# Scratch stores of the gathered embedding rows moved from the GpSimd queue to the Sync queue, with one completion semaphore

A Trainium2 kernel in raw Bass, reviewed for correctness before it was run.

## The reference

~~~python
import numpy as np
import jax
import jax.numpy as jnp
def _softmax(x, axis=-1):
    return jax.nn.softmax(x, axis=axis)
def _gelu(x):
    return jax.nn.gelu(x, approximate=True)
def _silu(x):
    return jax.nn.silu(x)
def _sigmoid(x):
    return jax.nn.sigmoid(x)
def _layernorm(x, axis=-1, eps=1e-05):
    m = jnp.mean(x, axis=axis, keepdims=True)
    v = jnp.var(x, axis=axis, keepdims=True)
    return (x - m) / jnp.sqrt(v + eps)
def _scatter_add(tgt, idx, src, axis=0):
    return tgt.at[idx].add(src)
def _segment_sum(src, seg, n):
    return jax.ops.segment_sum(src, seg, n)
kernel_name = 'mk_dlrm_tower_d1_rec_r8_64d8f0'
def setup_inputs(seed: int=0):
    np.random.seed(seed)
    _w = jnp.asarray
    def _rec_inputs():
        import jax
        import jax.numpy as jnp
        _tk = jax.random.key(seed)
        dense_ctx = jax.random.normal(jax.random.fold_in(_tk, 190), (512, 16), jnp.float32)
        ids = jnp.stack([jax.random.randint(jax.random.fold_in(_tk, 200 + f), (512,), 0, v, jnp.int32) for f, v in enumerate([125000, 1250, 1000, 1000, 1000, 1250, 12500, 1000, 1250, 12500, 1250, 125000, 1000, 1000, 1000, 1250, 1250, 125000, 125000, 125000, 12500, 1000, 125000, 1250, 125000, 125000, 125000, 12500, 12500, 125000, 125000, 1000, 1000, 12500, 125000, 125000, 125000, 1000, 1250])], axis=1)
        tbl_0 = 0.05 * jax.random.normal(jax.random.fold_in(_tk, 500 + 0), (125000, 16), jnp.float32)
        tbl_1 = 0.05 * jax.random.normal(jax.random.fold_in(_tk, 500 + 1), (1250, 16), jnp.float32)
        tbl_2 = 0.05 * jax.random.normal(jax.random.fold_in(_tk, 500 + 2), (1000, 16), jnp.float32)
        tbl_3 = 0.05 * jax.random.normal(jax.random.fold_in(_tk, 500 + 3), (1000, 16), jnp.float32)
        tbl_4 = 0.05 * jax.random.normal(jax.random.fold_in(_tk, 500 + 4), (1000, 16), jnp.float32)
        tbl_5 = 0.05 * jax.random.normal(jax.random.fold_in(_tk, 500 + 5), (1250, 16), jnp.float32)
        tbl_6 = 0.05 * jax.random.normal(jax.random.fold_in(_tk, 500 + 6), (12500, 16), jnp.float32)
        tbl_7 = 0.05 * jax.random.normal(jax.random.fold_in(_tk, 500 + 7), (1000, 16), jnp.float32)
        tbl_8 = 0.05 * jax.random.normal(jax.random.fold_in(_tk, 500 + 8), (1250, 16), jnp.float32)
        tbl_9 = 0.05 * jax.random.normal(jax.random.fold_in(_tk, 500 + 9), (12500, 16), jnp.float32)
        tbl_10 = 0.05 * jax.random.normal(jax.random.fold_in(_tk, 500 + 10), (1250, 16), jnp.float32)
        tbl_11 = 0.05 * jax.random.normal(jax.random.fold_in(_tk, 500 + 11), (125000, 16), jnp.float32)
        tbl_12 = 0.05 * jax.random.normal(jax.random.fold_in(_tk, 500 + 12), (1000, 16), jnp.float32)
        tbl_13 = 0.05 * jax.random.normal(jax.random.fold_in(_tk, 500 + 13), (1000, 16), jnp.float32)
        tbl_14 = 0.05 * jax.random.normal(jax.random.fold_in(_tk, 500 + 14), (1000, 16), jnp.float32)
        tbl_15 = 0.05 * jax.random.normal(jax.random.fold_in(_tk, 500 + 15), (1250, 16), jnp.float32)
        tbl_16 = 0.05 * jax.random.normal(jax.random.fold_in(_tk, 500 + 16), (1250, 16), jnp.float32)
        tbl_17 = 0.05 * jax.random.normal(jax.random.fold_in(_tk, 500 + 17), (125000, 16), jnp.float32)
        tbl_18 = 0.05 * jax.random.normal(jax.random.fold_in(_tk, 500 + 18), (125000, 16), jnp.float32)
        tbl_19 = 0.05 * jax.random.normal(jax.random.fold_in(_tk, 500 + 19), (125000, 16), jnp.float32)
        tbl_20 = 0.05 * jax.random.normal(jax.random.fold_in(_tk, 500 + 20), (12500, 16), jnp.float32)
        tbl_21 = 0.05 * jax.random.normal(jax.random.fold_in(_tk, 500 + 21), (1000, 16), jnp.float32)
        tbl_22 = 0.05 * jax.random.normal(jax.random.fold_in(_tk, 500 + 22), (125000, 16), jnp.float32)
        tbl_23 = 0.05 * jax.random.normal(jax.random.fold_in(_tk, 500 + 23), (1250, 16), jnp.float32)
        tbl_24 = 0.05 * jax.random.normal(jax.random.fold_in(_tk, 500 + 24), (125000, 16), jnp.float32)
        tbl_25 = 0.05 * jax.random.normal(jax.random.fold_in(_tk, 500 + 25), (125000, 16), jnp.float32)
        tbl_26 = 0.05 * jax.random.normal(jax.random.fold_in(_tk, 500 + 26), (125000, 16), jnp.float32)
        tbl_27 = 0.05 * jax.random.normal(jax.random.fold_in(_tk, 500 + 27), (12500, 16), jnp.float32)
        tbl_28 = 0.05 * jax.random.normal(jax.random.fold_in(_tk, 500 + 28), (12500, 16), jnp.float32)
        tbl_29 = 0.05 * jax.random.normal(jax.random.fold_in(_tk, 500 + 29), (125000, 16), jnp.float32)
        tbl_30 = 0.05 * jax.random.normal(jax.random.fold_in(_tk, 500 + 30), (125000, 16), jnp.float32)
        tbl_31 = 0.05 * jax.random.normal(jax.random.fold_in(_tk, 500 + 31), (1000, 16), jnp.float32)
        tbl_32 = 0.05 * jax.random.normal(jax.random.fold_in(_tk, 500 + 32), (1000, 16), jnp.float32)
        tbl_33 = 0.05 * jax.random.normal(jax.random.fold_in(_tk, 500 + 33), (12500, 16), jnp.float32)
        tbl_34 = 0.05 * jax.random.normal(jax.random.fold_in(_tk, 500 + 34), (125000, 16), jnp.float32)
        tbl_35 = 0.05 * jax.random.normal(jax.random.fold_in(_tk, 500 + 35), (125000, 16), jnp.float32)
        tbl_36 = 0.05 * jax.random.normal(jax.random.fold_in(_tk, 500 + 36), (125000, 16), jnp.float32)
        tbl_37 = 0.05 * jax.random.normal(jax.random.fold_in(_tk, 500 + 37), (1000, 16), jnp.float32)
        tbl_38 = 0.05 * jax.random.normal(jax.random.fold_in(_tk, 500 + 38), (1250, 16), jnp.float32)
        _rk = jax.random.fold_in(_tk, 7)
        W_top1 = 0.0606339 * jax.random.normal(jax.random.fold_in(_tk, 801), (272, 512), jnp.float32)
        W_top2 = 0.0441942 * jax.random.normal(jax.random.fold_in(_tk, 802), (512, 256), jnp.float32)
        W_top3 = 0.0625 * jax.random.normal(jax.random.fold_in(_tk, 803), (256, 1), jnp.float32)
        b_top1 = jnp.zeros((512,), jnp.float32)
        b_top2 = jnp.zeros((256,), jnp.float32)
        return (dense_ctx, ids, tbl_0, tbl_1, tbl_2, tbl_3, tbl_4, tbl_5, tbl_6, tbl_7, tbl_8, tbl_9, tbl_10, tbl_11, tbl_12, tbl_13, tbl_14, tbl_15, tbl_16, tbl_17, tbl_18, tbl_19, tbl_20, tbl_21, tbl_22, tbl_23, tbl_24, tbl_25, tbl_26, tbl_27, tbl_28, tbl_29, tbl_30, tbl_31, tbl_32, tbl_33, tbl_34, tbl_35, tbl_36, tbl_37, tbl_38, W_top1, b_top1, W_top2, b_top2, W_top3)
    dense_ctx, ids, tbl_0, tbl_1, tbl_2, tbl_3, tbl_4, tbl_5, tbl_6, tbl_7, tbl_8, tbl_9, tbl_10, tbl_11, tbl_12, tbl_13, tbl_14, tbl_15, tbl_16, tbl_17, tbl_18, tbl_19, tbl_20, tbl_21, tbl_22, tbl_23, tbl_24, tbl_25, tbl_26, tbl_27, tbl_28, tbl_29, tbl_30, tbl_31, tbl_32, tbl_33, tbl_34, tbl_35, tbl_36, tbl_37, tbl_38, W_top1, b_top1, W_top2, b_top2, W_top3 = _rec_inputs()
    def _L0_rec_setup():
        import jax, jax.numpy as jnp
        import numpy as np
        B, F0, D = (256, 39, 16)
        LAYER_SIZES = [128, 128, 128]
        key = jax.random.key(seed)
        ks = jax.random.split(key, 1 + 2 * len(LAYER_SIZES))
        inputs = jax.random.normal(ks[0], (B, F0, D), dtype=jnp.float32)
        out = {'inputs': inputs}
        field_nums = [F0]
        for i, size in enumerate(LAYER_SIZES):
            fk = field_nums[-1]
            fan_in = F0 * fk
            scale = np.sqrt(2.0 / (fan_in + size)).astype(np.float32)
            out[f'w{i}'] = jax.random.normal(ks[1 + 2 * i], (F0, fk, size), dtype=jnp.float32) * scale
            out[f'b{i}'] = jnp.zeros((size,), dtype=jnp.float32)
            field_nums.append(size // 2)
        return out
    _L0_rec_all = _L0_rec_setup()
    _L0_rec_in = {k: v for k, v in _L0_rec_all.items() if k in ('w0', 'w1', 'w2', 'b0', 'b1', 'b2')}
    del _L0_rec_all
    return {'dense_ctx': dense_ctx, 'ids': ids, 'tbl_0': tbl_0, 'tbl_1': tbl_1, 'tbl_2': tbl_2, 'tbl_3': tbl_3, 'tbl_4': tbl_4, 'tbl_5': tbl_5, 'tbl_6': tbl_6, 'tbl_7': tbl_7, 'tbl_8': tbl_8, 'tbl_9': tbl_9, 'tbl_10': tbl_10, 'tbl_11': tbl_11, 'tbl_12': tbl_12, 'tbl_13': tbl_13, 'tbl_14': tbl_14, 'tbl_15': tbl_15, 'tbl_16': tbl_16, 'tbl_17': tbl_17, 'tbl_18': tbl_18, 'tbl_19': tbl_19, 'tbl_20': tbl_20, 'tbl_21': tbl_21, 'tbl_22': tbl_22, 'tbl_23': tbl_23, 'tbl_24': tbl_24, 'tbl_25': tbl_25, 'tbl_26': tbl_26, 'tbl_27': tbl_27, 'tbl_28': tbl_28, 'tbl_29': tbl_29, 'tbl_30': tbl_30, 'tbl_31': tbl_31, 'tbl_32': tbl_32, 'tbl_33': tbl_33, 'tbl_34': tbl_34, 'tbl_35': tbl_35, 'tbl_36': tbl_36, 'tbl_37': tbl_37, 'tbl_38': tbl_38, 'W_top1': W_top1, 'b_top1': b_top1, 'W_top2': W_top2, 'b_top2': b_top2, 'W_top3': W_top3, 'L0_rec_w0': _L0_rec_in['w0'], 'L0_rec_w1': _L0_rec_in['w1'], 'L0_rec_w2': _L0_rec_in['w2'], 'L0_rec_b0': _L0_rec_in['b0'], 'L0_rec_b1': _L0_rec_in['b1'], 'L0_rec_b2': _L0_rec_in['b2']}
def reference(dense_ctx, ids, tbl_0, tbl_1, tbl_2, tbl_3, tbl_4, tbl_5, tbl_6, tbl_7, tbl_8, tbl_9, tbl_10, tbl_11, tbl_12, tbl_13, tbl_14, tbl_15, tbl_16, tbl_17, tbl_18, tbl_19, tbl_20, tbl_21, tbl_22, tbl_23, tbl_24, tbl_25, tbl_26, tbl_27, tbl_28, tbl_29, tbl_30, tbl_31, tbl_32, tbl_33, tbl_34, tbl_35, tbl_36, tbl_37, tbl_38, W_top1, b_top1, W_top2, b_top2, W_top3, L0_rec_w0, L0_rec_w1, L0_rec_w2, L0_rec_b0, L0_rec_b1, L0_rec_b2):
    import jax
    import jax.numpy as jnp
    def _L0_rec_ref(inputs, w0, w1, w2, b0, b1, b2):
        import jax, jax.numpy as jnp
        import numpy as np
        B, F0, D = (256, 39, 16)
        LAYER_SIZES = [128, 128, 128]
        x0 = inputs
        xk = inputs
        params = [(w0, b0), (w1, b1), (w2, b2)]
        n_layers = len(params)
        direct = []
        for idx, (W, b) in enumerate(params):
            z = jnp.einsum('bhd,bkd,hks->bsd', x0, xk, W) + b[None, :, None]
            z = jax.nn.relu(z)
            if idx != n_layers - 1:
                half = z.shape[1] // 2
                xk = z[:, :half, :]
                direct.append(z[:, half:, :])
            else:
                direct.append(z)
        logit = jnp.sum(jnp.concatenate(direct, axis=1), axis=-1)
        return logit
    e = jnp.stack([tbl_0[ids[:, 0]], tbl_1[ids[:, 1]], tbl_2[ids[:, 2]], tbl_3[ids[:, 3]], tbl_4[ids[:, 4]], tbl_5[ids[:, 5]], tbl_6[ids[:, 6]], tbl_7[ids[:, 7]], tbl_8[ids[:, 8]], tbl_9[ids[:, 9]], tbl_10[ids[:, 10]], tbl_11[ids[:, 11]], tbl_12[ids[:, 12]], tbl_13[ids[:, 13]], tbl_14[ids[:, 14]], tbl_15[ids[:, 15]], tbl_16[ids[:, 16]], tbl_17[ids[:, 17]], tbl_18[ids[:, 18]], tbl_19[ids[:, 19]], tbl_20[ids[:, 20]], tbl_21[ids[:, 21]], tbl_22[ids[:, 22]], tbl_23[ids[:, 23]], tbl_24[ids[:, 24]], tbl_25[ids[:, 25]], tbl_26[ids[:, 26]], tbl_27[ids[:, 27]], tbl_28[ids[:, 28]], tbl_29[ids[:, 29]], tbl_30[ids[:, 30]], tbl_31[ids[:, 31]], tbl_32[ids[:, 32]], tbl_33[ids[:, 33]], tbl_34[ids[:, 34]], tbl_35[ids[:, 35]], tbl_36[ids[:, 36]], tbl_37[ids[:, 37]], tbl_38[ids[:, 38]]], axis=1)
    z = _L0_rec_ref(e, L0_rec_w0, L0_rec_w1, L0_rec_w2, L0_rec_b0, L0_rec_b1, L0_rec_b2)
    z = z.reshape(z.shape[0], -1)
    h = jnp.concatenate([z, dense_ctx], axis=1)
    h = jnp.maximum(h @ W_top1 + b_top1, 0.0)
    h = jnp.maximum(h @ W_top2 + b_top2, 0.0)
    y = h @ W_top3
    return y
_drawn_inputs = setup_inputs
def setup_inputs(seed=0):
    import zlib
    import numpy as np
    out = dict(_drawn_inputs(seed))
    spreads = {'b_top1': (0.0, 2.0),
     'b_top2': (0.0, 2.0),
     'L0_rec_b0': (0.0, 0.342),
     'L0_rec_b1': (0.0, 0.547),
     'L0_rec_b2': (0.0, 0.8)}
    factors = {'tbl_0': 8.0,
     'tbl_1': 8.0,
     'tbl_2': 8.0,
     'tbl_3': 8.0,
     'tbl_4': 8.0,
     'tbl_5': 8.0,
     'tbl_6': 8.0,
     'tbl_7': 8.0,
     'tbl_8': 8.0,
     'tbl_9': 8.0,
     'tbl_10': 8.0,
     'tbl_11': 8.0,
     'tbl_12': 8.0,
     'tbl_13': 8.0,
     'tbl_14': 8.0,
     'tbl_15': 8.0,
     'tbl_16': 8.0,
     'tbl_17': 8.0,
     'tbl_18': 8.0,
     'tbl_19': 8.0,
     'tbl_20': 8.0,
     'tbl_21': 8.0,
     'tbl_22': 8.0,
     'tbl_23': 8.0,
     'tbl_24': 8.0,
     'tbl_25': 8.0,
     'tbl_26': 8.0,
     'tbl_27': 8.0,
     'tbl_28': 8.0,
     'tbl_29': 8.0,
     'tbl_30': 8.0,
     'tbl_31': 8.0,
     'tbl_32': 8.0,
     'tbl_33': 8.0,
     'tbl_34': 8.0,
     'tbl_35': 8.0,
     'tbl_36': 8.0,
     'tbl_37': 8.0,
     'tbl_38': 8.0,
     'L0_rec_w0': 8.0,
     'L0_rec_w1': 6.31,
     'L0_rec_w2': 4.648,
     'dense_ctx': 8.0}
    for name, (base, spread) in spreads.items():
        noise = np.random.default_rng([zlib.crc32(name.encode()), seed]).standard_normal(out[name].shape)
        drawn = base * np.exp(spread * noise) if base else spread * noise
        out[name] = jnp.asarray(drawn.astype(out[name].dtype))
    for name, factor in factors.items():
        out[name] = (out[name] * factor).astype(out[name].dtype)
    return out
~~~

## The kernel before

This version passed the check below.

~~~python
from contextlib import ExitStack
import numpy as np
import concourse.bass as bass
from concourse import mybir
F32 = mybir.dt.float32
F32R = mybir.dt.float32r
I32 = mybir.dt.int32
ALU = mybir.AluOpType
ACT = mybir.ActivationFunctionType
AX = mybir.AxisListType
P = 128
BATCH, FIELDS, DIM = 512, 39, 16
VOCABS = [125000, 1250, 1000, 1000, 1000, 1250, 12500, 1000, 1250, 12500, 1250, 125000, 1000, 1000,
          1000, 1250, 1250, 125000, 125000, 125000, 12500, 1000, 125000, 1250, 125000, 125000,
          125000, 12500, 12500, 125000, 125000, 1000, 1000, 12500, 125000, 125000, 125000, 1000, 1250]
LAYER = 128
HALF = LAYER // 2
N = 512
TB = N // DIM
TILES = BATCH // TB
OFFSETS = FIELDS // 2 + 1
OPC = P // FIELDS
ROWS0 = OPC * FIELDS
CHUNKS0 = -(-OFFSETS // OPC)
LAST0 = (OFFSETS - OPC * (CHUNKS0 - 1)) * FIELDS
CHUNKS = -(-FIELDS // 2)
X0_ROWS = FIELDS + OPC * CHUNKS0 - 1
GJ = -(-FIELDS * TB // P)
FULL_GP, REST_GJ = divmod(FIELDS * TB, GJ)
REPEAT_GP = (X0_ROWS - FIELDS) * TB // GJ
assert REPEAT_GP * GJ == (X0_ROWS - FIELDS) * TB
GROUPS0 = [("s", 0, 2), ("p", 4, 2), ("s", 2, 2), ("p", 6, 1)]
GROUPS12 = [("s", 0, 2), ("p", 2, 2), ("s", 4, 2), ("p", 6, 2), ("s", 8, 2), ("s", 10, 2),
            ("s", 12, 2), ("p", 14, 2), ("s", 16, 2), ("p", 18, 2)]
GROUPS = [GROUPS0, GROUPS12, GROUPS12]
QUAD = 4
QUADS = CHUNKS // QUAD
WIDE = 2
def of_kind(kind, layer):
    return [(c, k) for what, c, k in GROUPS[layer] if what == kind]
def up_to(kind, chunks):
    return sum(c + k <= chunks for c, k in of_kind(kind, 1))
def last_kind(q):
    return [kind for kind, c, k in GROUPS[1] if c + k <= QUAD * (q + 1)][-1]
S = [len(of_kind("s", layer)) for layer in range(3)]
PL = [len(of_kind("p", layer)) for layer in range(3)]
S_TILE, P_TILE = sum(S), sum(PL)
SPLIT_RING = 4
PSUM_RING = 2
PLAIN_RING = 5
assert P_TILE % PLAIN_RING == 0
assert 2 * S_TILE % SPLIT_RING == 0 and S_TILE % PSUM_RING == 0
H1, H2 = 512, 256
def build(nc, tables, ids, field_base, w0, w0_mirror, w1, w2, cin_bias, dense, wt1, bt1, wt2, bt2,
          wt3, y):
    x0_dram = nc.dram_tensor("x0_scratch", (TILES, X0_ROWS, N), F32, kind="Internal").ap()
    with ExitStack() as ctx:
        def sb(name, shape, dt=F32):
            return ctx.enter_context(nc.sbuf_tensor(name, shape, dt))
        def sem(name):
            return ctx.enter_context(nc.semaphore(name))
        ids_sb = sb("ids_sb", [P, TILES, GJ], I32)
        base_sb = sb("base_sb", [P, GJ], I32)
        rows_now = sb("rows_now", [P, 2, GJ], I32)
        gathered = sb("gathered", [P, 2, GJ * DIM])
        x0_pairs = sb("x0_pairs", [P, CHUNKS, N])
        x0_shifted = sb("x0_shifted", [P, CHUNKS0, N])
        x0_thrice = sb("x0_thrice", [P, N])
        xk_sb = sb("xk_sb", [P, 2, N])
        direct01 = sb("direct01", [P, N])
        direct2 = sb("direct2", [P, N])
        plain = sb("plain", [P, PLAIN_RING, WIDE, N])
        prod_hi = sb("prod_hi", [P, SPLIT_RING, WIDE, N], F32R)
        prod_lo = sb("prod_lo", [P, SPLIT_RING, WIDE, N], F32R)
        w_sb = [sb("w0_sb", [P, CHUNKS0, LAYER]), sb("w1_sb", [P, CHUNKS, LAYER]), sb("w2_sb", [P, CHUNKS, LAYER])]
        w0m_sb = sb("w0m_sb", [P, CHUNKS0, LAYER])
        w_hi = [sb(f"w{i}_hi", [P, S[i], WIDE, LAYER], F32R) for i in range(3)]
        w_lo = [sb(f"w{i}_lo", [P, S[i], WIDE, LAYER], F32R) for i in range(3)]
        bias = sb("bias", [P, 3])
        logits = sb("logits", [P, 2, BATCH])
        dense_sb = sb("dense_sb", [DIM, BATCH])
        wt1_sb = sb("wt1_sb", [P, 2, H1])
        wt1d_sb = sb("wt1d_sb", [DIM, H1])
        wt2_sb = sb("wt2_sb", [P, H1 // P, H2])
        wt3_sb = sb("wt3_sb", [P, H2 // P])
        bt1_sb = sb("bt1_sb", [P, H1 // P])
        bt2_sb = sb("bt2_sb", [P, H2 // P])
        y_sb = sb("y_sb", [1, BATCH])
        acc = [ctx.enter_context(nc.psum_tensor(f"acc{i}", [P, N], F32)) for i in range(2)]
        xk_ps = [ctx.enter_context(nc.psum_tensor(f"xk_ps{i}", [P, N], F32)) for i in range(2)]
        split = ctx.enter_context(nc.psum_tensor("split", [P, PSUM_RING, WIDE, N], F32))
        h1 = plain[:, 0:2].rearrange("p a b n -> p (a b) n")
        h2 = plain[:, 2]
        acc_h1 = split[:, :].rearrange("p a b n -> p (a b) n")
        acc_h2 = acc
        acc_y = xk_ps[0]
        ids_loaded = sem("ids_loaded")
        w0_loaded, w1_loaded, w2_loaded = sem("w0_loaded"), sem("w1_loaded"), sem("w2_loaded")
        bias_loaded, mlp_loaded = sem("bias_loaded"), sem("mlp_loaded")
        row_numbers = sem("row_numbers")
        rows_in = sem("rows_in")
        x0_stored = [sem(f"x0_stored{i}") for i in range(2)]
        shifted_in = sem("shifted_in")
        quad_in = [sem(f"quad_in{q}") for q in range(QUADS)]
        w0_added = sem("w0_added")
        w_rounded = sem("w_rounded")
        w_split = sem("w_split")
        split_ready, hi_ready, lo_ready, split_used = (
            sem("split_ready"), sem("hi_ready"), sem("lo_ready"), sem("split_used"))
        plain_ready, plain_used = sem("plain_ready"), sem("plain_used")
        acc_read = [sem(f"acc{i}_read") for i in range(3)]
        xk_in_psum = [sem(f"xk{i}_in_psum") for i in range(3)]
        xk_in_sbuf = [None, sem("xk1_in_sbuf"), sem("xk2_in_sbuf")]
        direct01_free, direct2_free = sem("direct01_free"), sem("direct2_free")
        h1_ready, h1_relu, h2_ready, h2_relu = sem("h1_ready"), sem("h1_relu"), sem("h2_ready"), sem("h2_relu")
        y_ready, y_copied, y_stored = sem("y_ready"), sem("y_copied"), sem("y_stored")
        def at(eng, t, per_tile, start=0):
            return start + per_tile * t if isinstance(t, int) else eng.snap(t * per_tile + start)
        def all_tiles(eng, tile):
            tile(0, 0)
            with eng.Fori(0, (TILES - 2) // 2) as turn:
                for i in (1, 2):
                    tile(eng.snap(turn * 2 + i), i % 2)
            tile(TILES - 1, (TILES - 1) % 2)
        def is_last(t):
            return isinstance(t, int) and t == TILES - 1
        def rows_of(layer):
            return ROWS0 if layer == 0 else P
        def over_chunks(xk, k):
            return xk.rearrange("p (o n) -> p o n", o=1).to_broadcast([xk.shape[0], k, N])
        def split_buffer(g, parity):
            return (S[0] + g + parity * S_TILE) % SPLIT_RING
        def psum_buffer(g):
            return (S[0] + g) % PSUM_RING
        def plain_buffer(g):
            return (PL[0] + g) % PLAIN_RING
        SHIFTED_INC = 16 * (OPC + 1)
        QUAD_INC = 16 * 2
        STORED_INC = 16 * 3
        block = ctx.enter_context(nc.Block())
        @block.sync
        def _(sp):
            sp.dma_start(ids_sb[:, :, :], ids.rearrange("t (p j) -> p t j", j=GJ)).then_inc(ids_loaded, 16)
            sp.dma_start(base_sb[:, :], field_base).then_inc(ids_loaded, 16)
            def load_shifted(t):
                a = x0_dram[t, 0]
                sp.dma_start(x0_thrice[0:ROWS0, :],
                             bass.AP(tensor=a.tensor, offset=a.offset, ap=[[0, OPC], [N, FIELDS], [1, N]])
                             ).then_inc(shifted_in, 16)
                for o in range(OPC):
                    sp.dma_start(x0_shifted[o * FIELDS:(o + 1) * FIELDS, :, :],
                                 bass.AP(tensor=a.tensor, offset=a.offset + o * N,
                                         ap=[[N, FIELDS], [OPC * N, CHUNKS0], [1, N]])
                                 ).then_inc(shifted_in, 16)
            def load_quad(t, q):
                c = QUAD * q
                a = x0_dram[t, 0]
                for i in range(2):
                    sp.dma_start(x0_pairs[i * HALF:(i + 1) * HALF, c:c + QUAD, :],
                                 bass.AP(tensor=a.tensor, offset=a.offset + (2 * c + i) * N,
                                         ap=[[0, HALF], [2 * N, QUAD], [1, N]])
                                 ).then_inc(quad_in[q], 16)
            sp.wait_ge(x0_stored[0], STORED_INC)
            load_shifted(0)
            for q in range(QUADS):
                load_quad(0, q)
            sp.wait_ge(split_ready, S[0])
            sp.wait_ge(plain_ready, PL[0])
            sp.wait_ge(x0_stored[1], STORED_INC)
            load_shifted(1)
            def next_quads(t):
                s, p = at(sp, t, S_TILE, S[0]), at(sp, t, P_TILE, PL[0])
                following = at(sp, t, 1, 1)
                for q in range(QUADS):
                    if last_kind(q) == "s":
                        sp.wait_ge(split_used, s + (S[1] + S[0] + up_to("s", QUAD * (q + 1))))
                    else:
                        sp.wait_ge(plain_used, p + (PL[1] + PL[0] + up_to("p", QUAD * (q + 1))))
                    load_quad(following, q)
            with sp.Fori(0, (TILES - 2) // 2) as turn:
                for i in range(2):
                    after_next = sp.snap(turn * 2 + (i + 2))
                    stored = sp.snap(turn * STORED_INC + 2 * STORED_INC)
                    next_quads(sp.snap(turn * 2 + i))
                    sp.wait_ge(x0_stored[i], stored)
                    load_shifted(after_next)
            next_quads(TILES - 2)
        @block.gpsimd
        def _(pool):
            pool.wait_ge(ids_loaded, 32)
            def number_rows(t, odd):
                pool.tensor_tensor(rows_now[:, odd, :],
                                   ids_sb[:, t, :] if isinstance(t, int) else
                                   ids_sb[:, bass.ds(t, 1), :].rearrange("p o j -> p (o j)"),
                                   base_sb[:, :], ALU.add).then_inc(row_numbers, 1)
                pool.wait_ge(row_numbers, 1)
            def gather(odd, j):
                pool.indirect_dma_start(
                    gathered[:, odd, j * DIM:(j + 1) * DIM], None, tables,
                    bass.IndirectOffsetOnAxis(ap=rows_now[:, odd, j:j + 1], axis=0)
                ).then_inc(rows_in, 16)
            def store(t, odd):
                pool.wait_ge(rows_in, at(pool, t, 16 * GJ, 16 * GJ))
                a = x0_dram[t, 0]
                m = GJ * DIM
                for first, parts, width, to in ((0, FULL_GP, m, 0), (FULL_GP, 1, REST_GJ * DIM, FULL_GP * m),
                                                (0, REPEAT_GP, m, FIELDS * N)):
                    pool.dma_start(bass.AP(tensor=a.tensor, offset=a.offset + to, ap=[[m, parts], [1, width]]),
                                   gathered[first:first + parts, odd, 0:width]).then_inc(x0_stored[odd], 16)
            def multiply(layer, i, g, parity):
                c, k = of_kind("p", layer)[i]
                rows = rows_of(layer)
                x0 = x0_shifted if layer == 0 else x0_pairs
                xk = x0_thrice[0:rows, :] if layer == 0 else xk_sb[:, parity, :]
                nc.gpsimd.tensor_tensor(plain[0:rows, plain_buffer(g), 0:k, :], x0[0:rows, c:c + k, :],
                                        over_chunks(xk, k), ALU.mult).then_inc(plain_ready, 1)
            for t in range(2):
                number_rows(t, t)
                pool.sem_clear(row_numbers)
                for j in range(GJ):
                    gather(t, j)
                store(t, t)
            pool.wait_ge(shifted_in, SHIFTED_INC)
            for i in range(PL[0]):
                multiply(0, i, i - PL[0], 0)
            def tile(t, parity):
                p = at(pool, t, P_TILE, PL[0])
                quads = at(pool, t, QUAD_INC, QUAD_INC)
                shifted = at(pool, t, SHIFTED_INC, 2 * SHIFTED_INC)
                ahead = not (isinstance(t, int) and t + 2 >= TILES)
                steps = [(1, i) for i in range(PL[1])]
                if not is_last(t):
                    steps += [(0, i) for i in range(PL[0])]
                steps += [(2, i) for i in range(PL[2])]
                if ahead:
                    pool.wait_ge(x0_stored[parity], stored_before(t))
                    number_rows(t + 2 if isinstance(t, int) else pool.snap(t + 2), parity)
                    pool.sem_clear(row_numbers)
                for n, (layer, i) in enumerate(steps):
                    if layer and not i:
                        pool.wait_ge(xk_in_sbuf[layer], t + 1)
                    if layer == 1:
                        pool.wait_ge(quad_in[of_kind("p", 1)[i][0] // QUAD], quads)
                    if layer == 0 and not i:
                        pool.wait_ge(shifted_in, shifted)
                    if not (isinstance(p, int) and p + n < PLAIN_RING):
                        pool.wait_ge(plain_used, p + (n + 1 - PLAIN_RING))
                    multiply(layer, i, n, parity)
                    if ahead and n < GJ:
                        gather(parity, n)
                if ahead:
                    store(t + 2 if isinstance(t, int) else pool.snap(t + 2), parity)
            def stored_before(t):
                if isinstance(t, int):
                    return STORED_INC * (t // 2 + 1)
                return pool.snap(t_half[0] + STORED_INC)
            t_half = [None]
            tile(0, 0)
            with pool.Fori(0, (TILES - 4) // 2) as turn:
                for i in (1, 2):
                    t_half[0] = pool.snap(turn * STORED_INC + STORED_INC * (i // 2))
                    tile(pool.snap(turn * 2 + i), i % 2)
            for t in range(TILES - 3, TILES):
                tile(t, t % 2)
            for odd in range(2):
                pool.wait_ge(x0_stored[odd], STORED_INC * (TILES // 2))
        @block.scalar
        def _(act):
            def load(out, source, loaded):
                act.dma_start(out, source).then_inc(loaded, 16)
            def load_weights(layer, w, loaded):
                whole = (CHUNKS - 1) * P
                load(w_sb[layer][:, 0:CHUNKS - 1, :], w[0:whole, :].rearrange("(c p) s -> p c s", p=P), loaded)
                load(w_sb[layer][0:HALF, CHUNKS - 1, :], w[whole:, :], loaded)
            load(w_sb[0][0:ROWS0, :, :], w0.rearrange("(c p) s -> p c s", p=ROWS0), w0_loaded)
            load(w0m_sb[0:ROWS0, :, :], w0_mirror.rearrange("(c p) s -> p c s", p=ROWS0), w0_loaded)
            load(bias[:, :], cin_bias, bias_loaded)
            load_weights(1, w1, w1_loaded)
            def round_weights(layer):
                rows = rows_of(layer)
                for i, (c, k) in enumerate(of_kind("s", layer)):
                    last = nc.scalar.copy(w_hi[layer][0:rows, i, 0:k, :], w_sb[layer][0:rows, c:c + k, :])
                last.then_inc(w_rounded, 1)
            act.wait_ge(w0_added, 1)
            round_weights(0)
            act.wait_ge(w1_loaded, 32)
            round_weights(1)
            act.wait_ge(bias_loaded, 16)
            def round_group(layer, i, s, g, parity):
                rows, k = rows_of(layer), of_kind("s", layer)[i][1]
                buf = split_buffer(g, parity)
                act.wait_ge(split_ready, s + (g + 1))
                if not (isinstance(s, int) and s + g < SPLIT_RING):
                    act.wait_ge(split_used, s + (g + 1 - SPLIT_RING))
                nc.scalar.copy(prod_hi[0:rows, buf, 0:k, :],
                               split[0:rows, psum_buffer(g), 0:k, :]).then_inc(hi_ready, 1)
            lower, upper = slice(0, HALF), slice(HALF, P)
            def relu(out, acc_in, layer, rows):
                return nc.scalar.activation(out, acc_in, ACT.Relu, bias=bias[rows, layer:layer + 1])
            def evacuate(layer, t, parity, used):
                direct, feeding = (lower, upper) if layer == 0 else (upper, lower)
                z = acc[parity]
                act.wait_ge(plain_used, used)
                relu(xk_sb[lower, parity, :], z[feeding, :], layer, feeding)
                relu(xk_sb[upper, parity, :], z[feeding, :], layer, feeding).then_inc(xk_in_sbuf[layer + 1], 1)
                act.wait_ge(xk_in_sbuf[layer + 1], t + 1)
                nc.scalar.copy(xk_ps[parity][:, :], xk_sb[:, parity, :]).then_inc(xk_in_psum[layer + 1], 1)
                if layer == 0:
                    act.wait_ge(direct01_free, t + 1)
                relu(direct01[direct, :], z[direct, :], layer, direct).then_inc(acc_read[layer], 1)
            def evacuate2(t, parity, used):
                act.wait_ge(plain_used, used)
                act.wait_ge(direct2_free, t + 1)
                relu(direct2[:, :], acc[parity][:, :], 2, slice(0, P)).then_inc(acc_read[2], 1)
            def x0_to_psum(parity, loads):
                act.wait_ge(shifted_in, loads)
                nc.scalar.copy(xk_ps[parity][0:ROWS0, :], x0_thrice[0:ROWS0, :]).then_inc(xk_in_psum[0], 1)
            x0_to_psum(0, SHIFTED_INC)
            for i in range(S[0]):
                round_group(0, i, S[0], i - S[0], 0)
            load_weights(2, w2, w2_loaded)
            for out, source in ((dense_sb[:, :], dense), (wt1d_sb[:, :], wt1[2 * P:, :]),
                                (wt1_sb[:, :, :], wt1[0:2 * P, :].rearrange("(c p) n -> p c n", p=P)),
                                (wt2_sb[:, :, :], wt2.rearrange("(c p) n -> p c n", p=P)),
                                (wt3_sb[:, :], wt3), (bt1_sb[:, :], bt1), (bt2_sb[:, :], bt2)):
                load(out, source, mlp_loaded)
            evacuate(0, 0, 0, PL[0])
            def tile(t, parity):
                s = at(act, t, S_TILE, S[0])
                shifted = at(act, t, SHIFTED_INC, 2 * SHIFTED_INC)
                before = (t - 1) if isinstance(t, int) else act.snap(t - 1)
                p = at(act, t, P_TILE, PL[0])
                for i in range(S[1]):
                    round_group(1, i, s, i, parity)
                    if i == 1 and not (isinstance(t, int) and t == 0):
                        evacuate2(before, 1 - parity, p)
                    if i == S[1] - 3 and not is_last(t):
                        x0_to_psum(1 - parity, shifted)
                    if i == 2 and isinstance(t, int) and t == 0:
                        act.wait_ge(w2_loaded, 32)
                        round_weights(2)
                g = S[1]
                if not is_last(t):
                    for i in range(S[0]):
                        round_group(0, i, s, g + i, parity)
                    g += S[0]
                evacuate(1, t, parity, p + PL[1])
                for i in range(S[2]):
                    round_group(2, i, s, g + i, parity)
                    if i == 1 and not is_last(t):
                        evacuate(0, t + 1 if isinstance(t, int) else act.snap(t + 1), 1 - parity,
                                 p + (PL[1] + PL[0]))
            all_tiles(act, tile)
            evacuate2(TILES - 1, (TILES - 1) % 2, P_TILE * TILES)
            act.wait_ge(mlp_loaded, 16 * 7)
            for m in range(H1 // P):
                act.wait_ge(h1_ready, m + 1)
                nc.scalar.activation(h1[:, m, :], acc_h1[:, m, :], ACT.Relu, bias=bt1_sb[:, m:m + 1]).then_inc(h1_relu, 1)
            for m in range(H2 // P):
                act.wait_ge(h2_ready, m + 1)
                nc.scalar.activation(h2[:, m, :], acc_h2[m][:, :], ACT.Relu, bias=bt2_sb[:, m:m + 1]).then_inc(h2_relu, 1)
            act.wait_ge(y_ready, 1)
            nc.scalar.copy(y_sb[:, :], acc_y[0:1, :]).then_inc(y_copied, 1)
            act.wait_ge(y_copied, 1)
            act.dma_start(y, y_sb[:, :]).then_inc(y_stored, 16)
            act.wait_ge(y_stored, 16)
        @block.vector
        def _(dve):
            dve.sem_inc(direct01_free, 1)
            dve.sem_inc(direct2_free, 1)
            dve.wait_ge(w0_loaded, 32)
            nc.vector.tensor_tensor(w_sb[0][0:ROWS0], w_sb[0][0:ROWS0], w0m_sb[0:ROWS0], ALU.add).then_inc(w0_added, 1)
            dve.wait_ge(w0_added, 1)
            def split_weights(layer):
                rows = rows_of(layer)
                dve.wait_ge(w_rounded, layer + 1)
                for i, (c, k) in enumerate(of_kind("s", layer)):
                    last = nc.vector.tensor_tensor(w_lo[layer][0:rows, i, 0:k, :], w_sb[layer][0:rows, c:c + k, :],
                                                   w_hi[layer][0:rows, i, 0:k, :].bitcast(F32), ALU.subtract)
                last.then_inc(w_split, 1)
            def multiply(layer, i, s, g, parity):
                c, k = of_kind("s", layer)[i]
                rows = rows_of(layer)
                x0 = x0_shifted if layer == 0 else x0_pairs
                if not (isinstance(s, int) and s + g < PSUM_RING):
                    dve.wait_ge(lo_ready, s + (g + 1 - PSUM_RING))
                nc.vector.tensor_tensor(split[0:rows, psum_buffer(g), 0:k, :], x0[0:rows, c:c + k, :],
                                        over_chunks(xk_ps[parity][0:rows, :], k), ALU.mult).then_inc(split_ready, 1)
            def rest(layer, i, s, g, parity):
                k = of_kind("s", layer)[i][1]
                rows = rows_of(layer)
                buf = split_buffer(g, parity)
                dve.wait_ge(hi_ready, s + (g + 1))
                nc.vector.tensor_tensor(prod_lo[0:rows, buf, 0:k, :], split[0:rows, psum_buffer(g), 0:k, :],
                                        prod_hi[0:rows, buf, 0:k, :].bitcast(F32),
                                        ALU.subtract).then_inc(lo_ready, 1)
            def sum_over_d(which, direct, t, ready, count, free):
                dve.wait_ge(ready, count)
                columns = slice(t * TB, (t + 1) * TB) if isinstance(t, int) else bass.ds(t * TB, TB)
                nc.vector.tensor_reduce(logits[:, which, columns],
                                        direct[:, :].rearrange("p (b d) -> p b d", d=DIM),
                                        AX.X, ALU.add).then_inc(free, 1)
            split_weights(0)
            dve.wait_ge(xk_in_psum[0], 1)
            for i in range(S[0]):
                multiply(0, i, S[0], i - S[0], 0)
            split_weights(1)
            for i in range(S[0]):
                rest(0, i, S[0], i - S[0], 0)
            def tile(t, parity):
                s = at(dve, t, S_TILE, S[0])
                quads = at(dve, t, QUAD_INC, QUAD_INC)
                first = isinstance(t, int) and t == 0
                dve.wait_ge(xk_in_psum[1], t + 1)
                for i in range(S[1]):
                    dve.wait_ge(quad_in[of_kind("s", 1)[i][0] // QUAD], quads)
                    multiply(1, i, s, i, parity)
                    if i:
                        rest(1, i - 1, s, i - 1, parity)
                    elif not first:
                        rest(2, S[2] - 1, s, -1, parity)
                    if i == 2 and not first:
                        sum_over_d(1, direct2, t - 1 if isinstance(t, int) else dve.snap(t - 1),
                                   acc_read[2], t, direct2_free)
                    if i == 3 and first:
                        split_weights(2)
                g = S[1]
                if not is_last(t):
                    dve.wait_ge(xk_in_psum[0], t + 2)
                    multiply(0, 0, s, g, 1 - parity)
                    rest(1, S[1] - 1, s, g - 1, parity)
                    for i in range(1, S[0]):
                        multiply(0, i, s, g + i, 1 - parity)
                        rest(0, i - 1, s, g + i - 1, parity)
                    rest(0, S[0] - 1, s, g + S[0] - 1, parity)
                    g += S[0]
                else:
                    rest(1, S[1] - 1, s, g - 1, parity)
                dve.wait_ge(xk_in_psum[2], t + 1)
                for i in range(S[2]):
                    multiply(2, i, s, g + i, parity)
                    if i:
                        rest(2, i - 1, s, g + i - 1, parity)
                    else:
                        sum_over_d(0, direct01, t, acc_read[1], t + 1, direct01_free)
            all_tiles(dve, tile)
            last = TILES - 1
            rest(2, S[2] - 1, S[0] + S_TILE * last, S[1] + S[2] - 1, last % 2)
            sum_over_d(1, direct2, last, acc_read[2], TILES, direct2_free)
        @block.tensor
        def _(pe):
            def contract(layer, parity, s, s_before, p, p_before, z_parity):
                i = {"s": 0, "p": 0}
                out = acc[z_parity][:, :]
                full = rows_of(layer)
                chunks, least = (CHUNKS0, LAST0) if layer == 0 else (CHUNKS, HALF)
                start = True
                for n, (kind, c, k) in enumerate(GROUPS[layer]):
                    g = i[kind]
                    i[kind] += 1
                    if kind == "p":
                        slot = plain_buffer(p_before + g)
                        pe.wait_ge(plain_ready, p + (p_before + g + 1))
                        for j in range(k):
                            rows = least if c + j == chunks - 1 else full
                            last = nc.tensor.matmul(out, w_sb[layer][0:rows, c + j, :], plain[0:rows, slot, j, :],
                                                    start=start, stop=(n == len(GROUPS[layer]) - 1 and j == k - 1))
                            start = False
                        last.then_inc(plain_used, 1)
                    else:
                        buf = split_buffer(s_before + g, parity)
                        pe.wait_ge(hi_ready, s + (s_before + g + 1))
                        for j in range(k):
                            for w in (w_lo, w_hi):
                                nc.tensor.matmul(out, w[layer][0:full, g, j, :], prod_hi[0:full, buf, j, :],
                                                 start=start, stop=False)
                                start = False
                        pe.wait_ge(lo_ready, s + (s_before + g + 1))
                        for j in range(k):
                            last = nc.tensor.matmul(out, w_hi[layer][0:full, g, j, :], prod_lo[0:full, buf, j, :],
                                                    start=False, stop=False)
                        last.then_inc(split_used, 1)
            pe.wait_ge(w_split, 1)
            contract(0, 0, S[0], -S[0], PL[0], -PL[0], 0)
            def tile(t, parity):
                s, p = at(pe, t, S_TILE, S[0]), at(pe, t, P_TILE, PL[0])
                first = isinstance(t, int) and t == 0
                if first:
                    pe.wait_ge(w_split, 2)
                pe.wait_ge(acc_read[0], t + 1)
                contract(1, parity, s, 0, p, 0, parity)
                s_before, p_before = S[1], PL[1]
                if not is_last(t):
                    if not first:
                        pe.wait_ge(acc_read[2], t)
                    contract(0, parity, s, s_before, p, p_before, 1 - parity)
                    s_before, p_before = s_before + S[0], p_before + PL[0]
                if first:
                    pe.wait_ge(w_split, 3)
                pe.wait_ge(acc_read[1], t + 1)
                contract(2, parity, s, s_before, p, p_before, parity)
            all_tiles(pe, tile)
            pe.wait_ge(mlp_loaded, 16 * 7)
            pe.wait_ge(direct01_free, TILES + 1)
            pe.wait_ge(direct2_free, TILES + 1)
            for m in range(H1 // P):
                cols = slice(m * P, (m + 1) * P)
                for c in range(2):
                    nc.tensor.matmul(acc_h1[:, m, :], wt1_sb[:, c, cols], logits[:, c, :], start=(c == 0), stop=False)
                nc.tensor.matmul(acc_h1[:, m, :], wt1d_sb[:, cols], dense_sb[:, :], start=False, stop=True).then_inc(h1_ready, 1)
            for m in range(H2 // P):
                cols = slice(m * P, (m + 1) * P)
                for c in range(H1 // P):
                    if m == 0:
                        pe.wait_ge(h1_relu, c + 1)
                    last = nc.tensor.matmul(acc_h2[m][:, :], wt2_sb[:, c, cols], h1[:, c, :], start=(c == 0),
                                            stop=(c == H1 // P - 1))
                last.then_inc(h2_ready, 1)
            for c in range(H2 // P):
                pe.wait_ge(h2_relu, c + 1)
                last = nc.tensor.matmul(acc_y[0:1, :], wt3_sb[:, c:c + 1], h2[:, c, :], start=(c == 0),
                                        stop=(c == H2 // P - 1))
            last.then_inc(y_ready, 1)
def kernel(**inputs):
    import concourse.bacc as bacc
    from concourse.bass_utils import run_bass_kernel_spmd
    ins = {k: np.asarray(v) for k, v in inputs.items()}
    h = np.arange(FIELDS)
    pad = OPC * CHUNKS0 - OFFSETS
    w0 = ins["L0_rec_w0"]
    w0_rows = np.stack([w0[h, (h + o) % FIELDS] for o in range(OFFSETS)])
    w0_mirror = np.stack([w0[(h + o) % FIELDS, h] for o in range(1, OFFSETS)])
    w0_rows = np.pad(w0_rows, ((0, pad), (0, 0), (0, 0)))
    w0_mirror = np.pad(w0_mirror, ((1, pad), (0, 0), (0, 0)))
    order = np.r_[HALF:LAYER, 0:HALF]
    first_row = np.concatenate([[0], np.cumsum(VOCABS)[:-1]]).astype(np.int32)
    ids = ins["ids"].reshape(TILES, TB, FIELDS).transpose(0, 2, 1)
    arrays = {
        "tables": np.concatenate([ins[f"tbl_{f}"] for f in range(FIELDS)], axis=0),
        "ids": np.concatenate([ids, ids[:, 0:1]], axis=1).reshape(TILES, P * GJ),
        "field_base": np.repeat(np.append(first_row, first_row[0]), TB).reshape(P, GJ),
        "w0": w0_rows.reshape(-1, LAYER)[:, order],
        "w0_mirror": w0_mirror.reshape(-1, LAYER)[:, order],
        "w1": ins["L0_rec_w1"].reshape(-1, LAYER),
        "w2": ins["L0_rec_w2"].reshape(-1, LAYER),
        "cin_bias": np.stack([ins["L0_rec_b0"][order], ins["L0_rec_b1"], ins["L0_rec_b2"]], axis=1),
        "dense": ins["dense_ctx"].T,
        "wt1": ins["W_top1"], "bt1": ins["b_top1"].reshape(-1, P).T,
        "wt2": ins["W_top2"], "bt2": ins["b_top2"].reshape(-1, P).T,
        "wt3": ins["W_top3"].reshape(-1, P).T,
    }
    arrays = {k: np.ascontiguousarray(v) for k, v in arrays.items()}
    nc = bacc.Bacc("TRN2", target_bir_lowering=False, num_devices=1)
    aps = {k: nc.dram_tensor(k, v.shape, mybir.dt.from_np(v.dtype), kind="ExternalInput").ap()
           for k, v in arrays.items()}
    y = nc.dram_tensor("y", (1, BATCH), F32, kind="ExternalOutput").ap()
    build(nc, y=y, **aps)
    result = run_bass_kernel_spmd(nc, [arrays], core_ids=[0])
    return result.results[0]["y"].reshape(BATCH, 1)
~~~

## The change

The change takes the three `x0_dram` stores per batch tile off the GpSimd instruction stream and issues them from the Sync engine, which already issues every load that reads that scratch. GpSimd then no longer pauses for its gathers to land and can go on multiplying and gathering, while Sync waits for `rows_in`, stores, waits for the store and reloads. Because Sync waits out each tile's store before it issues the next, the two per-parity `x0_stored` semaphores become one that counts 48 per tile. The prologue's two ready-waits before `load_shifted(1)` become a single wait on `plain_used`.

~~~diff
--- before.py
+++ after.py
@@ -98,9 +98,9 @@
         w0_loaded, w1_loaded, w2_loaded = sem("w0_loaded"), sem("w1_loaded"), sem("w2_loaded")
         bias_loaded, mlp_loaded = sem("bias_loaded"), sem("mlp_loaded")
         row_numbers = sem("row_numbers")
         rows_in = sem("rows_in")
-        x0_stored = [sem(f"x0_stored{i}") for i in range(2)]
+        x0_stored = sem("x0_stored")
         shifted_in = sem("shifted_in")
         quad_in = [sem(f"quad_in{q}") for q in range(QUADS)]
         w0_added = sem("w0_added")
         w_rounded = sem("w_rounded")
@@ -151,23 +151,32 @@
                     sp.dma_start(x0_shifted[o * FIELDS:(o + 1) * FIELDS, :, :],
                                  bass.AP(tensor=a.tensor, offset=a.offset + o * N,
                                          ap=[[N, FIELDS], [OPC * N, CHUNKS0], [1, N]])
                                  ).then_inc(shifted_in, 16)
+            def store(t, odd):
+                sp.wait_ge(rows_in, at(sp, t, 16 * GJ, 16 * GJ))
+                a = x0_dram[t, 0]
+                m = GJ * DIM
+                for first, parts, width, to in ((0, FULL_GP, m, 0), (FULL_GP, 1, REST_GJ * DIM, FULL_GP * m),
+                                                (0, REPEAT_GP, m, FIELDS * N)):
+                    sp.dma_start(bass.AP(tensor=a.tensor, offset=a.offset + to, ap=[[m, parts], [1, width]]),
+                                 gathered[first:first + parts, odd, 0:width]).then_inc(x0_stored, 16)
             def load_quad(t, q):
                 c = QUAD * q
                 a = x0_dram[t, 0]
                 for i in range(2):
                     sp.dma_start(x0_pairs[i * HALF:(i + 1) * HALF, c:c + QUAD, :],
                                  bass.AP(tensor=a.tensor, offset=a.offset + (2 * c + i) * N,
                                          ap=[[0, HALF], [2 * N, QUAD], [1, N]])
                                  ).then_inc(quad_in[q], 16)
-            sp.wait_ge(x0_stored[0], STORED_INC)
+            store(0, 0)
+            sp.wait_ge(x0_stored, STORED_INC)
             load_shifted(0)
             for q in range(QUADS):
                 load_quad(0, q)
-            sp.wait_ge(split_ready, S[0])
-            sp.wait_ge(plain_ready, PL[0])
-            sp.wait_ge(x0_stored[1], STORED_INC)
+            store(1, 1)
+            sp.wait_ge(plain_used, PL[0])
+            sp.wait_ge(x0_stored, 2 * STORED_INC)
             load_shifted(1)
             def next_quads(t):
                 s, p = at(sp, t, S_TILE, S[0]), at(sp, t, P_TILE, PL[0])
                 following = at(sp, t, 1, 1)
@@ -178,12 +187,12 @@
                         sp.wait_ge(plain_used, p + (PL[1] + PL[0] + up_to("p", QUAD * (q + 1))))
                     load_quad(following, q)
             with sp.Fori(0, (TILES - 2) // 2) as turn:
                 for i in range(2):
+                    next_quads(sp.snap(turn * 2 + i))
                     after_next = sp.snap(turn * 2 + (i + 2))
-                    stored = sp.snap(turn * STORED_INC + 2 * STORED_INC)
-                    next_quads(sp.snap(turn * 2 + i))
-                    sp.wait_ge(x0_stored[i], stored)
+                    store(after_next, i)
+                    sp.wait_ge(x0_stored, at(sp, after_next, STORED_INC, STORED_INC))
                     load_shifted(after_next)
             next_quads(TILES - 2)
         @block.gpsimd
         def _(pool):
@@ -198,16 +207,8 @@
                 pool.indirect_dma_start(
                     gathered[:, odd, j * DIM:(j + 1) * DIM], None, tables,
                     bass.IndirectOffsetOnAxis(ap=rows_now[:, odd, j:j + 1], axis=0)
                 ).then_inc(rows_in, 16)
-            def store(t, odd):
-                pool.wait_ge(rows_in, at(pool, t, 16 * GJ, 16 * GJ))
-                a = x0_dram[t, 0]
-                m = GJ * DIM
-                for first, parts, width, to in ((0, FULL_GP, m, 0), (FULL_GP, 1, REST_GJ * DIM, FULL_GP * m),
-                                                (0, REPEAT_GP, m, FIELDS * N)):
-                    pool.dma_start(bass.AP(tensor=a.tensor, offset=a.offset + to, ap=[[m, parts], [1, width]]),
-                                   gathered[first:first + parts, odd, 0:width]).then_inc(x0_stored[odd], 16)
             def multiply(layer, i, g, parity):
                 c, k = of_kind("p", layer)[i]
                 rows = rows_of(layer)
                 x0 = x0_shifted if layer == 0 else x0_pairs
@@ -218,9 +219,8 @@
                 number_rows(t, t)
                 pool.sem_clear(row_numbers)
                 for j in range(GJ):
                     gather(t, j)
-                store(t, t)
             pool.wait_ge(shifted_in, SHIFTED_INC)
             for i in range(PL[0]):
                 multiply(0, i, i - PL[0], 0)
             def tile(t, parity):
@@ -232,10 +232,10 @@
                 if not is_last(t):
                     steps += [(0, i) for i in range(PL[0])]
                 steps += [(2, i) for i in range(PL[2])]
                 if ahead:
-                    pool.wait_ge(x0_stored[parity], stored_before(t))
-                    number_rows(t + 2 if isinstance(t, int) else pool.snap(t + 2), parity)
+                    pool.wait_ge(x0_stored, at(pool, t, STORED_INC, STORED_INC))
+                    number_rows(at(pool, t, 1, 2), parity)
                     pool.sem_clear(row_numbers)
                 for n, (layer, i) in enumerate(steps):
                     if layer and not i:
                         pool.wait_ge(xk_in_sbuf[layer], t + 1)
@@ -247,24 +247,14 @@
                         pool.wait_ge(plain_used, p + (n + 1 - PLAIN_RING))
                     multiply(layer, i, n, parity)
                     if ahead and n < GJ:
                         gather(parity, n)
-                if ahead:
-                    store(t + 2 if isinstance(t, int) else pool.snap(t + 2), parity)
-            def stored_before(t):
-                if isinstance(t, int):
-                    return STORED_INC * (t // 2 + 1)
-                return pool.snap(t_half[0] + STORED_INC)
-            t_half = [None]
             tile(0, 0)
             with pool.Fori(0, (TILES - 4) // 2) as turn:
                 for i in (1, 2):
-                    t_half[0] = pool.snap(turn * STORED_INC + STORED_INC * (i // 2))
                     tile(pool.snap(turn * 2 + i), i % 2)
             for t in range(TILES - 3, TILES):
                 tile(t, t % 2)
-            for odd in range(2):
-                pool.wait_ge(x0_stored[odd], STORED_INC * (TILES // 2))
         @block.scalar
         def _(act):
             def load(out, source, loaded):
                 act.dma_start(out, source).then_inc(loaded, 16)
~~~

## The check

The check is the build for the chip, then a run in the instruction-level simulator with its race detector on. The run must end, and the outputs must be finite and agree with the reference within bounds. The ways it can end:

A. it passes
B. a data race: two accesses to the same memory (SBUF, PSUM or DRAM) that nothing orders, a PSUM bank conflict among them
C. a semaphore race: a wait that different increments can meet, or an increment or clear that is not ordered with a wait and can change what the wait sees
D. deadlock or hang: instructions wait on each other for ever, whether the build finds the cycle, the simulator stops, or the run times out
E. NaN or inf turns up in an output or on the way
F. wrong values: finite, but they differ from the reference by more than the check allows
G. a read of memory that was never written or still holds another tile's data, or an access out of bounds
H. the build refuses the kernel: no space, an operand or instruction that the hardware rules do not allow, or a check of the builder such as low-precision accumulation
I. the chip stops the program with an error

## The review, before the run

**Constants.** TILES = 16, GJ = 10, so a tile has 10 gathers and adds 160 to `rows_in`. STORED_INC = 48, SHIFTED_INC = 64, PL = [2, 4, 4], P_TILE = 10.

**`rows_in`: least trust.** The increments come from `gather(...)`, GpSimd indirect DMAs with `.then_inc(rows_in, 16)`. The only wait is now on Sync: `sp.wait_ge(rows_in, at(sp, t, 16 * GJ, 16 * GJ))`.

In the old code GpSimd itself waited inside `store` before it could issue the next tile's gathers. At most one tile's ten gathers were outstanding, and 160·(t+1) meant all of them. That wait has left the GpSimd stream.

- Prologue: `for t in range(2)` now issues gathers 0–9 of tile 0 and then 0–9 of tile 1. Nothing between them waits on `rows_in`; `row_numbers` only orders the index add. Twenty DMAs, worth 320, can be in flight while Sync waits for 160.
- Each gather adds its 16 in parts as separate DMA engines finish. The Trainium skill's page "DMA: Bandwidth & Descriptors" says completion is not ordered across engines, and that two DMAs in flight on one semaphore can fill each other's count. Nine gathers of tile 0 plus sixteen units from tile 1 also make 160. `store(0, 0)` could then read a column block of `gathered[:, 0]` that has not landed.
- Loop: GpSimd tile t+1 starts with `pool.wait_ge(x0_stored, ...)` for 48·(t+2). That proves store t+1, hence gathers through t+1. Gathers t+2, issued during tile t, may still be in flight.
- The first wait that implies store t+2 is `shifted_in` at step 4 (layer 0). Gathers 0–3 of tile t+3 are issued before it, so up to 64 foreign units can help meet 160·(t+3).

Two parities of `gathered` do not help, since the semaphore is shared. No other wait restores the order.

**`x0_stored`.** Sync waits 48 after `store(0, 0)`, 96 after `store(1, 1)`, and 48·(after_next+1) in each trip. Stores of two tiles never overlap, so one semaphore is enough. GpSimd's 48·(t+1) identifies store t. Safe.

**Reuse of `gathered` and `rows_now`.** Tile t+2 overwrites parity t%2 after store t is complete. Store t follows the `rows_in` wait, so this is safe only as far as that wait is.

**`load_shifted(1)` behind `plain_used` ≥ 2.** GROUPS0 ends with a "p" group. Before its matmul PE has waited `lo_ready` for both "s" groups, which implies DVE's multiplies and ACT's `x0_to_psum(0)`. It has also waited `plain_ready` 2. All readers of `x0_shifted` and `x0_thrice` are covered. Safe.

**`load_shifted(after_next)`.** `next_quads(t)` ends on `plain_used` ≥ p+10, past layer 0 of tile t+1. Safe.

**DRAM scratch.** Store t writes only tile t's slice. Every load of it follows the Sync wait for that store. Safe.

**Deadlock.** Store t+2 needs the gathers of GpSimd tile t. That tile needs quads t and shifted t+1, both issued in earlier Sync work. No cycle.

**Trip counts.** Sync stores 0, 1, then 2..15. GpSimd gathers 0, 1, then t+2 for t = 0..13. They match. Sync's last store wait covers the removed tail wait.

**Shapes.** The 124-, 1- and 64-partition pieces are unchanged. There is no cast, so the Sync queue may carry them. The dynamic offset has the same form as in `load_shifted`.

**Numerics.** No arithmetic is changed.

The one escape is a detector that treats DMAs of one queue as completing in order.

A 0.15, B 0.08, C 0.71, D 0.02, E 0.01, F 0.01, G 0.01, H 0.01, I 0.00
Forecast: C

## The result

The version failed with a semaphore race.

~~~text
SemaphoreRace: SP (I-55) waits for semaphore $107 rows_in >= 160, which can be met by Pool (I-325) (incremented it to 16), Pool (I-328) (incremented it to 32), Pool (I-331) (incremented it to 48), Pool (I-334) (incremented it to 64), Pool (I-337) (incremented it to 80), Pool (I-340) (incremented it to 96), Pool (I-343) (incremented it to 112), Pool (I-346) (incremented it to 128), Pool (I-349) (incremented it to 144), Pool (I-352) (incremented it to 160) and also by Pool (I-358) (incremented it to 176), Pool (I-361) (incremented it to 192), Pool (I-364) (incremented it to 208), Pool (I-367) (incremented it to 224), Pool (I-370) (incremented it to 240), Pool (I-373) (incremented it to 256), Pool (I-376) (incremented it to 272), Pool (I-379) (incremented it to 288), Pool (I-382) (incremented it to 304), Pool (I-385) (incremented it to 320): on hardware the wait may pass after either.
~~~

## The repair

A later version passed the same check. Against the failing version:

~~~diff
--- before.py
+++ after.py
@@ -98,8 +98,8 @@
         w0_loaded, w1_loaded, w2_loaded = sem("w0_loaded"), sem("w1_loaded"), sem("w2_loaded")
         bias_loaded, mlp_loaded = sem("bias_loaded"), sem("mlp_loaded")
         row_numbers = sem("row_numbers")
-        rows_in = sem("rows_in")
-        x0_stored = sem("x0_stored")
+        rows_in = [sem(f"rows_in{i}") for i in range(2)]
+        x0_stored = [sem(f"x0_stored{i}") for i in range(2)]
         shifted_in = sem("shifted_in")
         quad_in = [sem(f"quad_in{q}") for q in range(QUADS)]
         w0_added = sem("w0_added")
@@ -152,14 +152,14 @@
                                  bass.AP(tensor=a.tensor, offset=a.offset + o * N,
                                          ap=[[N, FIELDS], [OPC * N, CHUNKS0], [1, N]])
                                  ).then_inc(shifted_in, 16)
-            def store(t, odd):
-                sp.wait_ge(rows_in, at(sp, t, 16 * GJ, 16 * GJ))
+            def store(t, odd, half):
+                sp.wait_ge(rows_in[odd], at(sp, half, 16 * GJ, 16 * GJ))
                 a = x0_dram[t, 0]
                 m = GJ * DIM
                 for first, parts, width, to in ((0, FULL_GP, m, 0), (FULL_GP, 1, REST_GJ * DIM, FULL_GP * m),
                                                 (0, REPEAT_GP, m, FIELDS * N)):
                     sp.dma_start(bass.AP(tensor=a.tensor, offset=a.offset + to, ap=[[m, parts], [1, width]]),
-                                 gathered[first:first + parts, odd, 0:width]).then_inc(x0_stored, 16)
+                                 gathered[first:first + parts, odd, 0:width]).then_inc(x0_stored[odd], 16)
             def load_quad(t, q):
                 c = QUAD * q
                 a = x0_dram[t, 0]
@@ -168,14 +168,14 @@
                                  bass.AP(tensor=a.tensor, offset=a.offset + (2 * c + i) * N,
                                          ap=[[0, HALF], [2 * N, QUAD], [1, N]])
                                  ).then_inc(quad_in[q], 16)
-            store(0, 0)
-            sp.wait_ge(x0_stored, STORED_INC)
+            store(0, 0, 0)
+            sp.wait_ge(x0_stored[0], STORED_INC)
             load_shifted(0)
             for q in range(QUADS):
                 load_quad(0, q)
-            store(1, 1)
+            store(1, 1, 0)
             sp.wait_ge(plain_used, PL[0])
-            sp.wait_ge(x0_stored, 2 * STORED_INC)
+            sp.wait_ge(x0_stored[1], STORED_INC)
             load_shifted(1)
             def next_quads(t):
                 s, p = at(sp, t, S_TILE, S[0]), at(sp, t, P_TILE, PL[0])
@@ -190,8 +190,9 @@
                 for i in range(2):
                     next_quads(sp.snap(turn * 2 + i))
                     after_next = sp.snap(turn * 2 + (i + 2))
-                    store(after_next, i)
-                    sp.wait_ge(x0_stored, at(sp, after_next, STORED_INC, STORED_INC))
+                    stored = sp.snap(turn * STORED_INC + 2 * STORED_INC)
+                    store(after_next, i, sp.snap(turn + 1))
+                    sp.wait_ge(x0_stored[i], stored)
                     load_shifted(after_next)
             next_quads(TILES - 2)
         @block.gpsimd
@@ -207,7 +208,7 @@
                 pool.indirect_dma_start(
                     gathered[:, odd, j * DIM:(j + 1) * DIM], None, tables,
                     bass.IndirectOffsetOnAxis(ap=rows_now[:, odd, j:j + 1], axis=0)
-                ).then_inc(rows_in, 16)
+                ).then_inc(rows_in[odd], 16)
             def multiply(layer, i, g, parity):
                 c, k = of_kind("p", layer)[i]
                 rows = rows_of(layer)
@@ -223,7 +224,7 @@
             pool.wait_ge(shifted_in, SHIFTED_INC)
             for i in range(PL[0]):
                 multiply(0, i, i - PL[0], 0)
-            def tile(t, parity):
+            def tile(t, parity, half):
                 p = at(pool, t, P_TILE, PL[0])
                 quads = at(pool, t, QUAD_INC, QUAD_INC)
                 shifted = at(pool, t, SHIFTED_INC, 2 * SHIFTED_INC)
@@ -233,7 +234,7 @@
                     steps += [(0, i) for i in range(PL[0])]
                 steps += [(2, i) for i in range(PL[2])]
                 if ahead:
-                    pool.wait_ge(x0_stored, at(pool, t, STORED_INC, STORED_INC))
+                    pool.wait_ge(x0_stored[parity], at(pool, half, STORED_INC, STORED_INC))
                     number_rows(at(pool, t, 1, 2), parity)
                     pool.sem_clear(row_numbers)
                 for n, (layer, i) in enumerate(steps):
@@ -248,12 +249,12 @@
                     multiply(layer, i, n, parity)
                     if ahead and n < GJ:
                         gather(parity, n)
-            tile(0, 0)
+            tile(0, 0, 0)
             with pool.Fori(0, (TILES - 4) // 2) as turn:
                 for i in (1, 2):
-                    tile(pool.snap(turn * 2 + i), i % 2)
+                    tile(pool.snap(turn * 2 + i), i % 2, pool.snap(turn + i // 2))
             for t in range(TILES - 3, TILES):
-                tile(t, t % 2)
+                tile(t, t % 2, t // 2)
         @block.scalar
         def _(act):
             def load(out, source, loaded):
~~~

## Why

**The fault.** All gathers of both parities increment one semaphore: `.then_inc(rows_in, 16)`. With GJ = 10, each batch tile adds 160. Sync waits for a running total: `sp.wait_ge(rows_in, at(sp, t, 16 * GJ, 16 * GJ))`.

A running total identifies "tile t has landed" only if no gather of a later tile can add to the count before tile t's gathers have all landed. In the passing version GpSimd enforced this itself. Its `store` began with `pool.wait_ge(rows_in, ...)`, and the next tile's gathers came later in the same instruction stream. The change moved `store` to Sync, and that wait left the GpSimd stream with it.

**How the message comes about.** In the GpSimd prologue, `for t in range(2)` now issues the ten gathers for t = 0 and then the ten for t = 1. Between them stand only the index add, its wait on `row_numbers` and the clear. None of these waits for a gather.

Counted out, the message lists ten Pool instructions that raise the value from 16 to 160, which are trip 0. Ten more raise it from 176 to 320, which are trip 1. The wait `rows_in >= 160` is the one in `store(0, 0)`. Nothing orders the second ten after that wait, so increments of either set can help meet it.

The same hole exists in the loop, though the message names only the prologue. GpSimd tile t+1 waits for 48·(t+2) on `x0_stored`, which shows store t+1 complete. The gathers for tile t+2 may still be in flight. Gathers 0–3 for tile t+3 are then issued before the `shifted_in` wait at step 4, which is the first wait that implies store t+2. No run shows this case reported.

**What the repair does.** The lines that remove the fault are:
- `rows_in = [sem(f"rows_in{i}") for i in range(2)]`
- `.then_inc(rows_in[odd], 16)`
- `sp.wait_ge(rows_in[odd], at(sp, half, 16 * GJ, 16 * GJ))`
- the `half` values passed to Sync's `store`, since each parity now counts its own tiles: 0 in the prologue, `turn + 1` in the loop.

In the prologue, trip 1 now increments the other semaphore. For one parity, tile t+2's gathers follow GpSimd's wait for store t. Sync issues store t only after its own `rows_in[odd]` wait has passed. A later tile of the same parity therefore cannot contribute to that wait. This is a real ordering, not a silenced check.

**What has nothing to do with the message.** The repair also splits `x0_stored` by parity again and passes `half` to GpSimd's `tile` for it. In the failing code Sync waits out each tile's store before it issues the next, so the single count of 48 per tile already named one store. By the code, splitting `rows_in` alone should be enough; that smaller repair is not run. The stores stay on Sync in the repaired version and the `plain_used` wait before `load_shifted(1)` is kept, so neither of these is wrong in itself.

**Not settled.** The output shows a single finding. Whether it would have objected to the single `x0_stored` is not shown.

## On a chip

Harm on a chip is possible: some DMA engines can run ahead into tile 1's gathers and bring the count to 160 while a slower engine still owes rows of tile 0, so `store(0, 0)` would copy stale bytes of `gathered` to `x0_dram`. This rests on the Trainium skill's "DMA: Bandwidth & Descriptors", which reports stale reads on trn2 when two DMAs in flight share a semaphore; no chip run of this kernel is shown.

## The review in hindsight

The review named the fault, the letter and the very wait that the tool reported. The deciding step was to ask what the moved wait had also been doing: "That wait has left the GpSimd stream." It then counted twenty gathers, worth 320, against a wait for 160. It also rejected double buffering as an excuse: "Two parities of `gathered` do not help, since the semaphore is shared."

Its worked example is loose. "Nine gathers of tile 0 plus sixteen units from tile 1" would need engines to post for tile 1 when none had posted for tile 0's tenth gather. By the same skill page, an engine's semaphore write lands only after that engine's earlier writes, and on this path all sixteen engines post for each DMA. A mix that fits is ten engines at eleven posts, five at ten and one at none, which is also 160. The conclusion is unchanged.

Its finding that one `x0_stored` was safe agrees with the code, but the repair split that semaphore as well, so no run tests the finding.

## What to carry to other kernels

When a DMA or its completion wait moves to another engine, check what else the wait was ordering in the stream it leaves. A wait for a running total names a particular transfer only while no later increment of that semaphore can arrive before that transfer has fully landed. At each wait, beginning with the prologue, count the highest total that the increments issued by then could reach; if it exceeds the target, look for what holds the later ones back until the named transfer has landed. If nothing does, a semaphore for each buffer slot is one mend, and the slot's next transfer must still be ordered after that wait. Two slots for the data do not help while both count on one semaphore.
